# A change to a kernel

A Trainium2 kernel in raw Bass. Each change is traced through the code before it is run; then its result is given, and at the end why.

## The inputs

From the reference program:

~~~python
kernel_name = 'mk_gnn_ffn_d1_gnn_r8_331f6f'
~~~

The reference program's inputs, by name, type and shape:

~~~text
x: float32 [1250, 512]
src: int32 [21250]
dst: int32 [21250]
L0_gnn_W1: float32 [512, 2048]
L0_gnn_b1: float32 [2048]
L0_gnn_W2: float32 [2048, 512]
L0_gnn_b2: float32 [512]
L0_ffn_wg: float32 [512, 16]
L0_ffn_w0: float32 [16, 512, 1024]
L0_ffn_w1: float32 [16, 512, 1024]
L0_ffn_wo: float32 [16, 1024, 512]
~~~

## The kernel

This version passes the check below. Parts that the changes do not touch are left out, as marked.

~~~python
from contextlib import ExitStack
import concourse.bass as bass
from concourse import mybir
F32 = mybir.dt.float32
F32R = mybir.dt.float32r
F16 = mybir.dt.float16
BF16 = mybir.dt.bfloat16
I32 = mybir.dt.int32
ALU = mybir.AluOpType
ACT = mybir.ActivationFunctionType
AX_X = mybir.AxisListType.X
P = 128
# ... lines 13 to 15 left out
SLOTS = 224
SB = SLOTS - P
NO_NODE = 1300
def gnn_moe_kernel(nc, x, src, dst, W1, b1, W2, b2, wg, w0, w1, wo, out):
    N, D = x.shape
    H = W1.shape[1]
    NE = src.shape[0]
    X, _, M = w0.shape
    NT = -(-N // P)
    NP = NT * P
    LAST = N - (NT - 1) * P
    KT, HT, MT = D // P, H // P, M // P
    G = D // GROUP
    ET = -(-NE // P)
# ... lines 30 to 44 left out
    BMAX = (2 * N + X * SLOTS) // SLOTS
    NIDX = BMAX + 1
    NCH = [(0, 512), (512, 512), (1024, NP - 1024)]
    CCH = [(0, 512), (512, 512), (1024, N - 1024)]
    ZC = 256
    NZ = NP // ZC
    HQ = 2
    HG = HT // HQ
# ... lines 53 to 60 stand in the diff
        def sem(name):
            return ctx.enter_context(nc.semaphore(name))
# ... lines 63 to 65 left out
        def at(name, offset, shape, dt=F32):
            return nc.alloc_sbuf_tensor_at(name, shape, dt, offset=arena_base + offset)
# ... lines 68 to 86 left out
        lo_c = at("lo_c", 75744, [P, EC])
        key_c = at("key_c", 76448, [P, EC])
# ... lines 89 to 95 stand in the diff
        key_a = at("key_a", 107520, [P, 2, P])
        key_f = at("key_f", 108544, [P, 2, P])
        junk = at("junk", 109568, [P, 2, D])
        xs_r = at("xs_r", 105472, [P, NT, D], F32R)
        xs_l = at("xs_l", 125952, [P, NT, D], F32R)
# ... lines 101 to 120 left out
        xt = at("xt", 51200, [P, NT, D])
# ... lines 122 to 124 left out
        xn2 = at("xn2", 83968, [P, 2, D])
        xnT = at("xnT", 79872, [P, 2, D])
        LW = NT * X
        gate = at("gate", 71680, [P, 9, LW])
# ... lines 129 to 136 left out
        raw = [at(f"raw{i}", offset, [P, KT * 512])
               for i, offset in enumerate((146432, 154624, 162816, 130048, 138240, 71680))]
        xT_r = at("xT_r", 171008, [P, KT, SLOTS], F32R)
        xT_top = xT_r.bitcast(BF16)
        xT_l = at("xT_l", 85760, [P, KT, SLOTS], BF16)
        hT_r = at("hT_r", 174592, [P, MT, SLOTS], F32R)
        hT_top = hT_r.bitcast(BF16)
# ... lines 144 to 153 stand in the diff
        ident = sb("ident", [P, P])
        minus_half = sb("minus_half", [P, 16])
# ... lines 156 to 159 left out
        run_table = sb("run_table", [1, NW], I32)
# ... lines 161 to 165 left out
        dinv = sb("dinv", [P, NT])
# ... lines 167 to 175 left out
        tok = sb("tok", [P, NT])
        routed = sb("routed", [P, (NT + 1) * X], F16)
        upper_h = sb("upper_h", [P, P], F16)
# ... lines 179 to 188 stand in the diff
        bef = sb("bef", [1, 34])
        block_tokens = sb("block_tokens", [1, 32], I32)
        tokens_f = sb("tokens_f", [1, 32])
        over_f = sb("over_f", [1, 32])
        width_f = sb("width_f", [1, 2, 32])
# ... lines 194 to 208 stand in the diff
        dve = sem("dve")
        lo_ready, lo_turned = sem("lo_ready"), sem("lo_turned")
# ... lines 211 to 215 left out
        any_ready, any_free = sem("any_ready"), sem("any_free")
        ln_summed, ln_negated, ln_centred, ln_squared = (sem(n) for n in ("ln_summed", "ln_negated", "ln_centred", "ln_squared"))
        c_built, ct_done = sem("c_built"), sem("ct_done")
        any_built, any_taken = sem("any_built"), sem("any_taken")
# ... lines 220 to 249 left out
        st_xn = [sem("st_xn0"), sem("st_xn1")]
        exp_in = sem("exp_in")
        exp_out = sem("exp_out")
        routes = sem("routes")
# ... lines 254 to 260 stand in the diff
        xT_done = sem("xT_done")
        ld_raw = [sem(f"ld_raw{i}") for i in range(6)]
        rounded = [sem(f"rounded{i}") for i in range(6)]
        rested = [sem(f"rested{i}") for i in range(6)]
        xT_round = sem("xT_round")
        wo_used = sem("wo_used")
        g_ps, u_ps = sem("g_ps"), sem("u_ps")
        silu_done = sem("silu_done")
        h_done = sem("h_done")
        h_round = sem("h_round")
# ... lines 271 to 281 stand in the diff
        def rows(w, half):
            return lambda e: w[bass.ds(e, 1), half * HM:(half + 1) * HM, :].rearrange("o (j p) d -> p (o j) d", p=P)
        W0A, W1A, W0B, W1B, WOA, WOB = range(6)
        PLACE = ((0, 0), (1, 0), (0, 1), (1, 1), (2, 0), (2, 1))
        SOURCE = (columns(w0, 0), columns(w1, 0), columns(w0, 1), columns(w1, 1), rows(wo, 0), rows(wo, 1))
        PAIRS = MT // 2
        NARROW = 64
        REL_CONSTS, SEL_CONSTS, WINDOW_CONSTS, CONSTS = 6, 11, 16, 21
# ... lines 290 to 297 left out
        def _(sp):
            sp.wait_ge(edge_pad, 1)
            for q, e in ((2, dst), (0, src)):
                sp.dma_start(erow[:, q, :], e[0:P * P].rearrange("(j p) -> j p", p=P)).then_inc(ld_edge, 16)
                sp.dma_start(erow[0:EFULL, q + 1, :],
                             e[P * P:(P + EFULL) * P].rearrange("(j p) -> j p", p=P)).then_inc(ld_edge, 16)
                if EREST:
                    sp.dma_start(erow[EFULL:EFULL + 1, q + 1, 0:EREST],
                                 e[(P + EFULL) * P:NE].rearrange("(a p) -> a p", a=1)).then_inc(ld_edge, 16)
            sp.wait_ge(x_pad, 1)
            sp.dma_start(x_in[:, 0:NT - 1, :], x[0:(NT - 1) * P, :].rearrange("(t p) d -> p t d", p=P)).then_inc(ld_x, 16)
            sp.dma_start(x_in[0:LAST, NT - 1, :], x[(NT - 1) * P:N, :]).then_inc(ld_x, 16)
# ... lines 310 to 318 stand in the diff
            sp.wait_ge(xs_ready, NT)
            load_group(0)
            with sp.Fori(0, HG - 1) as g:
                sp.wait_ge(w1_rest, g + 1)
                sp.wait_ge(w2_rest, g + 1)
                load_group(g + 1)
            def reload(t):
                n = P if t < NT - 1 else LAST
                sp.dma_start(x_re[0:n, t % 4, :], x[t * P:t * P + n, :]).then_inc(ld_xre[t % 4], 16)
            sp.wait_ge(y_split, NT)
            for t in range(4):
                reload(t)
            sp.wait_ge(y_ps, HG * NT + 1)
            def load(piece, e):
                sp.dma_start(raw[piece][:, :].rearrange("p (k m) -> p k m", m=512), SOURCE[piece](e)).then_inc(ld_raw[piece], 16)
            for piece in (W0A, W1A, W0B):
                load(piece, 0)
# ... lines 336 to 349 stand in the diff
                    sp.wait_ge(rested[piece], b + 1)
                    load(piece, own)
            with sp.Fori(0, last_block) as b:
                load_down(b)
                nxt = sp.value_load(block_expert[0:1, bass.ds(b + 1, 1)], min_val=0, max_val=X - 1)
                for piece in (W0A, W1A, W0B, W1B):
# ... lines 356 to 366 stand in the diff
            g.memset(erow[:, :, :], NO_NODE).then_inc(edge_pad, 1)
            for edge, base in ((wlo, 0), (whi, W - 1)):
                g.iota(edge[:, :], pattern=[[W, NW]], base=base, channel_multiplier=0,
                       allow_small_or_imprecise_dtypes=True).then_inc(consts, 1)
            g.memset(upper_h[:, :], 1.0).then_inc(consts, 1)
            pool.wait_ge(consts, 3)
            g.affine_select(out=upper_h[:, :], in_=upper_h[:, :], compare_op=ALU.is_ge, fill=0.0, base=-1,
                            pattern=[[1, P]], channel_multiplier=-1).then_inc(consts, 1)
            g.memset(ones_h[:, :], 1.0).then_inc(consts, 1)
            g.iota(jcol_h[:, :], pattern=[[P, 2]], base=0, channel_multiplier=1,
                   allow_small_or_imprecise_dtypes=True).then_inc(consts, 1)
            g.iota(six[:, :], pattern=[[1, U]], base=-int(FAR), channel_multiplier=0,
                   allow_small_or_imprecise_dtypes=True).then_inc(consts, 1)
            g.memset(ident[:, :], 0.0).then_inc(consts, 1)
            pool.wait_ge(consts, 8)
            g.affine_select(out=ident[:, :], in_=ident[:, :], compare_op=ALU.not_equal, fill=1.0, base=0,
                            pattern=[[-1, P]], channel_multiplier=1).then_inc(consts, 1)
            g.iota(jcol[:, :], pattern=[[P, 2]], base=0, channel_multiplier=1,
                   allow_small_or_imprecise_dtypes=True).then_inc(consts, 1)
            g.iota(woff[:, :], pattern=[[SPREAD, NW], [0, U]], base=0, channel_multiplier=0,
                   allow_small_or_imprecise_dtypes=True).then_inc(consts, 1)
            g.iota(iota_h[:, :], pattern=[[1, HW]], base=1, channel_multiplier=0,
                   allow_small_or_imprecise_dtypes=True).then_inc(consts, 1)
            pool.wait_ge(consts, 12)
            g.tensor_copy(ident_h[:, :], ident[:, :]).then_inc(consts, 1)
            g.memset(oh_lo[:, ET:EC, :], 0.0).then_inc(consts, 1)
            g.iota(limit[0:1, 0:WHOLE], pattern=[[PACE, WHOLE]], base=LEAD - U, channel_multiplier=0,
                   allow_small_or_imprecise_dtypes=True).then_inc(consts, 1)
            g.memset(limit[0:1, WHOLE:NW], float(EC)).then_inc(consts, 1)
            g.memset(ones[:, :], 1.0).then_inc(consts, 1)
            g.memset(valid[:, :], 1.0).then_inc(consts, 1)
            g.memset(minus_half[:, :], -0.5).then_inc(consts, 1)
            g.iota(c16[:, :], pattern=[[0, NT], [-1, X]], base=X, channel_multiplier=0,
                   allow_small_or_imprecise_dtypes=True).then_inc(consts, 1)
            g.iota(bidx[:, :], pattern=[[1, 32]], base=0, channel_multiplier=0,
                   allow_small_or_imprecise_dtypes=True).then_inc(consts, 1)
            pool.wait_ge(consts, CONSTS)
            g.affine_select(out=valid[:, :], in_=valid[:, :], compare_op=ALU.is_ge, fill=0.0, base=N - 1,
                            pattern=[[-P, NT]], channel_multiplier=-1).then_inc(consts, 1)
# ... lines 406 to 418 stand in the diff
            rsqrt_degrees(0)
            rsqrt(2, small[:, 0, :], small[:, 1, :], NT)
# ... lines 421 to 424 left out
            for t in range(NT):
                rsqrt(t + 5, pow_out[:, t % 2, :], pow_in[:, t % 2, :], G + 1)
# ... lines 427 to 468 stand in the diff
            def add_row(t):
                if t >= 2:
                    act.wait_ge(ln_summed, t - 1)
                s.activation(junk[:, t % 2, :], x_in[:, t, :], ACT.Copy, accum_out=ln_sum[:, t:t + 1]).then_inc(ln_summed, 1)
            def negate():
                act.wait_ge(ln_summed, NT)
                s.activation(ln_neg[:, :], ln_sum[:, :], ACT.Copy, scale=-1.0 / D).then_inc(ln_negated, 1)
# ... lines 476 to 483 left out
            def round_xs(t):
                q = next(q for q, (a, b) in enumerate(CHUNK_TILES) if a <= t < b)
                act.wait_ge(scl_ready, q + 1)
                s.activation(xs_r[:, t, :], x_in[:, t, :], ACT.Copy, scale=scl[:, t:t + 1]).then_inc(xs_round, 1)
            EARLY = 4
            act.wait_ge(consts, CONSTS)
            s.activation(ones_r[:, :], ones[:, :], ACT.Copy).then_inc(ones_ready, 1)
# ... lines 491 to 495 left out
            with act.If(is_uneven == 1):
                with act.Fori(0, NW) as w:
                    act.wait_ge(any_built, w + 1)
                    s.activation(CT[:, :, bass.ds(w * W, W)], ps[:, 4, 0:HW].rearrange("p (a n) -> p a n", a=NT),
                                 ACT.Copy).then_inc(any_taken, 1)
# ... lines 501 to 508 left out
            with act.If(is_uneven == 0):
                for w in range(NW):
                    act.wait_ge(c_built, w + 1)
                    s.activation(CTr[:, :, windows_of(w)], ps[:, 4 + w % 2, 0:HW].rearrange("p (a n) -> p a n", a=NT),
                                 ACT.Copy).then_inc(ct_done, 1)
# ... lines 514 to 525 left out
            def round_w1(g):
                act.wait_ge(ld_w1, g * 16 + 16)
                act.wait_ge(z_ps, g * (NZ * HQ) + 1)
                s.activation(W1_r[:, :, :], raw1[:, :, :], ACT.Copy).then_inc(w1_round, 1)
            def round_w2(g):
                act.wait_ge(ld_w2, g * 16 + 16)
                act.wait_ge(y_ps, g * NT + 1)
                s.activation(W2_r[:, :, :], raw2[:, :, :], ACT.Copy).then_inc(w2_round, 1)
# ... lines 534 to 536 left out
            for lo, w in NCH:
                for m in range(KT):
                    act.wait_ge(agg_scaled, n + 1)
                    s.activation(agg_r[:, m, lo:lo + w], agg_f[:, n % 2, 0:w], ACT.Copy).then_inc(agg_round, 1)
                    n += 1
            def take_b1(g):
                s.activation(b1_now[:, :], b1c[:, bass.ds(g * HQ, HQ)], ACT.Copy).then_inc(b1_taken, 1)
                act.wait_ge(b1_taken, g + 1)
            def hidden(g, c):
                for h in range(HQ):
# ... lines 547 to 552 left out
                    s.activation(z_r[:, c % 2, h, :], z_f[:, h, :], ACT.Copy).then_inc(z_round, 1)
# ... lines 554 to 561 left out
            def round_weights(piece, n):
                act.wait_ge(ld_raw[piece], n * 16)
                m, half = PLACE[piece]
                s.activation(w_r[:, m, half, :], raw[piece][:, :], ACT.Copy).then_inc(rounded[piece], 1)
            def round_y(c):
                for t in (2 * c, 2 * c + 1):
                    act.wait_ge(y_done, (HG - 1) * NT + t + 2)
                    s.activation(y_r[:, t, :], yacc[:, t, :], ACT.Copy, scale=dinv[:, t:t + 1]).then_inc(y_round, 1)
# ... lines 570 to 574 left out
            for t in range(NT + 4):
# ... lines 576 to 578 left out
                if t >= 4:
                    act.wait_ge(xnT_ps, t - 3)
                    s.activation(xnT[:, t % 2, :], ps[:, 2 + t % 2, :], ACT.Copy).then_inc(xnT_done, 1)
# ... lines 582 to 585 left out
            s.activation(tops[:, 3, :], tops[:, 2, :], ACT.Exp).then_inc(exp_out, 1)
# ... lines 587 to 589 left out
            last_block = act.value_load(block_expert[0:1, 32:33], min_val=X - 1, max_val=BMAX - 1)
            def take_xT(b):
                act.wait_ge(g_trans, b + 2)
                s.activation(xT_r[:, :, 0:P], ps[:, 0, :].rearrange("p (k n) -> p k n", k=KT), ACT.Copy)
                s.activation(xT_r[:, :, P:SLOTS], ps[:, 1, 0:KT * SB].rearrange("p (k n) -> p k n", k=KT), ACT.Copy).then_inc(xT_round, 1)
            def gate(b, p):
                act.wait_ge(g_ps, b * PAIRS + p + 1)
                s.activation(sil[:, p % 2, :, :], ps[:, 2 + p % 2, 0:2 * SLOTS].rearrange("p (j n) -> p j n", j=2),
                             ACT.Silu).then_inc(silu_done, 1)
# ... lines 599 to 611 stand in the diff
                round_weights(WOA, b + 1)
                round_hidden(b, 0)
                gate(b, 1)
                act.wait_ge(yb_ps, b + 1)
                round_weights(WOB, b + 1)
                round_hidden(b, 1)
                for p, piece in ((2, W0A), (3, W1A)):
                    gate(b, p)
                    if not last:
                        act.wait_ge(u_ps, b * PAIRS + PAIRS // 2)
                        round_weights(piece, b + 2)
                    round_hidden(b, p)
                if not last:
                    take_xT(b + 1)
# ... lines 626 to 637 stand in the diff
            steps = [0]
            def then(ins):
                steps[0] += 1
# ... lines 641 to 649 stand in the diff
            src_i, dst_i = erow[:, 0:2, :], erow[:, 2:4, :]
            for q in range(2):
# ... lines 652 to 654 left out
            v.wait_ge(consts, REL_CONSTS)
            for q in range(2):
                V.tensor_scalar(reach[:, q, :], whi[:, :], spans[:, 0, q:q + 1], None, ALU.is_ge)
            V.tensor_scalar(lo_f[:, :, :], lo_i[:, :, :], 1.0, None, ALU.add).then_inc(lo_ready, 1)
# ... lines 659 to 672 left out
            v.wait_ge(consts, SEL_CONSTS)
            V.tensor_tensor(sel[:, :, :, :].rearrange("p q w i -> p (q w) i"),
                            pos[:, :, :].rearrange("p q w -> p (q w)").unsqueeze(2).broadcast_to([P, 2 * NW, U]),
                            six[:, :].unsqueeze(1).broadcast_to([P, 2 * NW, U]), ALU.is_equal).then_inc(sel_ready, 1)
# ... lines 677 to 682 left out
            v.wait_ge(consts, WINDOW_CONSTS)
# ... lines 684 to 708 left out
            def variances():
                v.wait_ge(ln_squared, NT)
                V.tensor_scalar(small[:, 1, :], ln_sq[:, :], 1.0 / D, LN_EPS, ALU.mult, ALU.add).then_inc(rsqrt_in, 1)
            def make_scl(q):
                a, b = CHUNK_TILES[q]
                v.wait_ge(rsqrt_out, max(DINV_MADE[q], 2))
                V.tensor_tensor(scl[:, a:b], dinv[:, a:b], small[:, 0, a:b], ALU.mult).then_inc(scl_ready, 1)
# ... lines 716 to 743 left out
            with v.Else():
# ... lines 745 to 749 left out
                with v.Fori(0, NW) as w:
                    with v.Fori(0, MAXG) as i:
                        n = w * MAXG + i
                        v.wait_ge(any_free, n + 1)
# ... lines 754 to 787 left out
                V.tensor_copy(W1_b[:, :, :], raw1[:, :, :])
                V.tensor_tensor(W1_l[:, :, :], raw1[:, :, :], W1_r[:, :, :].bitcast(F32), ALU.subtract).then_inc(w1_rest, 1)
# ... lines 790 to 796 stand in the diff
            places = [(m, lo, w) for lo, w in NCH for m in range(KT)]
            def scale(n):
# ... lines 799 to 821 left out
            def add_up(g, c):
                if c == 0:
                    v.wait_ge(yacc_zero, 1)
                for t in (2 * c, 2 * c + 1):
                    v.wait_ge(y_ps, g * NT + (t + 2))
                    V.tensor_tensor(yacc[:, t, :], ps[:, t % 4, :], yacc[:, t, :], ALU.add).then_inc(y_done, 1)
# ... lines 828 to 845 left out
            def take_z(t):
                v.wait_ge(o_ps, t + 1)
                V.scalar_tensor_tensor(zn[:, t % 2, :], ps[:, 4 + t % 3, :], dinv[:, t:t + 1], b2b[:, :], ALU.mult,
                                       ALU.add).then_inc(o_read, 1)
            def make_xn(t):
                if t >= 2:
                    v.wait_ge(st_xn[t % 2], 16 * (t // 2))
# ... lines 853 to 881 left out
            def rest_weights(piece, n):
                m, half = PLACE[piece]
                v.wait_ge(rounded[piece], n)
                V.tensor_tensor(w_l[:, m, half, :], raw[piece][:, :], w_r[:, m, half, :].bitcast(F32),
                                ALU.subtract).then_inc(rested[piece], 1)
# ... lines 887 to 891 left out
            g3 = lambda j: gate[:, j, :].rearrange("p (t e) -> p t e", e=X)
            c3 = c16[:, :].rearrange("p (t e) -> p t e", e=X)
            over = lambda ap: ap.unsqueeze(2).broadcast_to([P, NT, X])
            logits = ps[:, 7, 0:LW]
            for k in range(2):
# ... lines 897 to 900 left out
                then(V.tensor_reduce(tops[:, 7, :], g3(3), AX_X, ALU.max))
                then(V.tensor_tensor(g3(4 + k), c3, over(tops[:, 7, :]), ALU.is_equal))
                if k == 0:
                    then(V.scalar_tensor_tensor(gate[:, 1, :], gate[:, 4, :], -3.0e38, logits, ALU.mult, ALU.add))
            V.tensor_tensor(tops[:, 2, :], tops[:, 1, :], tops[:, 0, :], ALU.subtract).then_inc(exp_in, 1)
            then(V.tensor_tensor(gate[:, 6, :], gate[:, 4, :], gate[:, 5, :], ALU.add))
            V.tensor_tensor(routed[:, 0:LW].rearrange("p (t e) -> p t e", e=X), g3(6), over(valid[:, :]), ALU.mult).then_inc(routes, 1)
            v.wait_ge(exp_out, 1)
# ... lines 909 to 914 stand in the diff
            def to_whole(out, value, tmp):
                then(V.tensor_scalar(tmp, value, ROUND, None, ALU.add))
                then(V.tensor_scalar(out, tmp, -ROUND, None, ALU.add))
            then(V.tensor_scalar(rt[:, 1, :], rt[:, 0, :], 1.0 / SLOTS, 0.5 - 0.5 / SLOTS, ALU.mult, ALU.add))
            to_whole(rt[:, 2, :], rt[:, 1, :], rt[:, 3, :])
            then(V.tensor_scalar(rt[:, 2, :], rt[:, 2, :], 1.0, None, ALU.max))
            by_expert = lambda a: rt[:, a, :].unsqueeze(1).broadcast_to([P, X, X])
            then(V.scalar_tensor_tensor(rt[:, 7, :], rt[:, 0, :], -float(X), rt[:, 8, :], ALU.mult, ALU.add))
# ... lines 923 to 930 left out
            to_whole(part[:, 1, :, :], part[:, 0, :, :], part[:, 2, :, :])
            then(V.scalar_tensor_tensor(part[:, 2, :, :], part[:, 1, :, :], -float(SLOTS), slotf[:, :, :], ALU.mult, ALU.add))
            blocks_of = oh_block[:, :, :].rearrange("p (k t) b -> p k t b", k=2)
            V.tensor_tensor(blocks_of, bidx[:, :].unsqueeze(1).unsqueeze(1).broadcast_to([P, 2, NT, 32]),
                            part[:, 1, :, :].unsqueeze(3).broadcast_to([P, 2, NT, 32]), ALU.is_equal)
            for k in range(2):
                for t in range(NT):
# ... lines 938 to 946 stand in the diff
            V.tensor_tensor(bt, blocks, experts(rt[0:1, 5, :]), ALU.is_ge)
            then(V.tensor_tensor(bt2, blocks, experts(rt[0:1, 4, :]), ALU.is_ge))
            then(V.tensor_tensor(bt2, bt2, bt, ALU.subtract))
            then(V.tensor_tensor(bt, bt2, experts(c16[0:1, 0:X]), ALU.mult))
            then(V.tensor_reduce(bef[0:1, 0:32], bt, AX_X, ALU.add))
            then(V.tensor_scalar(bef[0:1, 0:32], bef[0:1, 0:32], -1.0, float(X), ALU.mult, ALU.add))
# ... lines 953 to 955 left out
            V.tensor_copy(block_expert[0:1, :], bef[0:1, :]).then_inc(blocks_ready, 1)
# ... lines 957 to 970 left out
            V.tensor_copy(block_width[0:1, :], width_f[0:1, 0, :]).then_inc(tokens_known, 1)
            def take_xT(b):
# ... lines 973 to 975 left out
                V.tensor_tensor(xT_l[:, :, P:SLOTS], ps[:, 1, 0:KT * SB].rearrange("p (k n) -> p k n", k=KT),
                                xT_r[:, :, P:SLOTS].bitcast(F32), ALU.subtract).then_inc(xT_done, 1)
# ... lines 978 to 992 stand in the diff
                v.wait_ge(u_ps, b * PAIRS + p + 1)
                v.wait_ge(silu_done, b * PAIRS + p + 1)
                V.tensor_tensor(h_f[:, p % 2, :, :], ps[:, 4 + p % 2, 0:2 * SLOTS].rearrange("p (j n) -> p j n", j=2),
                                sil[:, p % 2, :, :], ALU.mult).then_inc(h_done, 1)
            def rest_hidden(b, p):
                v.wait_ge(h_done, b * PAIRS + p + 3)
# ... lines 999 to 1010 stand in the diff
                    if piece in (WOA, WOB):
                        rest_weights(piece, b + 1)
# ... lines 1013 to 1036 stand in the diff
            pe.wait_ge(consts, REL_CONSTS)
            pe.wait_ge(rel_ready, 1)
            T.matmul(ps[:, 1, 0:NW], upper_h[:, :], rel[:, 0, :], start=True, stop=True)
# ... lines 1040 to 1045 left out
            pe.wait_ge(consts, SEL_CONSTS)
# ... lines 1047 to 1056 left out
            pe.wait_ge(consts, CONSTS)
# ... lines 1058 to 1097 left out
            with pe.If(is_uneven == 1):
# ... lines 1099 to 1101 left out
                with pe.Fori(0, NW) as w:
                    pe.wait_ge(any_taken, w + 1)
# ... lines 1104 to 1106 left out
                    with pe.Fori(0, MAXG) as i:
# ... lines 1108 to 1111 left out
                        last.then_inc(any_free, 1)
                    T.matmul(ps[:, 4, 0:HW], oh_lo[:, ET, :], iota_h[:, :], start=False, stop=True).then_inc(any_built, 1)
                pe.wait_ge(any_taken, NW + 1)
# ... lines 1115 to 1122 left out
            with pe.If(is_uneven == 0):
                for w in range(NW):
                    if w % FETCH == 0:
                        firsts = nc.values_load_multi_w_load_instructions(run_table[0:1, w:w + FETCH], engines=[pe.engine],
                                                                          min_val=0, max_val=ET)[1]
# ... lines 1128 to 1241 left out
            T.matmul(ps[:, 6, 0:(NT + 1) * X].rearrange("p (t e) -> p t e", e=X), ones_h[:, :],
                     routed[:, LW:LW + X].unsqueeze(1).broadcast_to([P, NT + 1, X]), start=False, stop=True).then_inc(rank_ps, 1)
            for j in range(2 * NT):
                pe.wait_ge(place_ready, j + 1)
                T.matmul(ps[:, 7, 0:32], oh_place[:, j, 0:P], oh_block[:, j, :], start=j == 0, stop=j == 2 * NT - 1)
                last = T.matmul(ps[0:SB, 1, 0:32], oh_place[:, j, P:SLOTS], oh_block[:, j, :], start=j == 0, stop=j == 2 * NT - 1)
            last.then_inc(slots_ps, 1)
            def turn_rows(b):
                pe.wait_ge(gath_a, b * 16 + 16)
                for k in range(KT):
                    T.transpose(ps[:, 0, k * P:(k + 1) * P], grow[:, 0, k * P:(k + 1) * P], ident[:, :])
                pe.wait_ge(gath_b, b * 16 + 16)
                for k in range(KT):
                    last = T.transpose(ps[:, 1, k * SB:(k + 1) * SB], grow[0:SB, 1, k * P:(k + 1) * P], ident[0:SB, 0:SB])
                last.then_inc(g_trans, 1)
# ... lines 1257 to 1259 left out
            def expert(b, n_parts):
# ... lines 1261 to 1263 left out
                for p in range(PAIRS):
                    half = p // (PAIRS // 2)
                    if p % (PAIRS // 2) == 0:
                        for piece in ((W0A, W1A), (W0B, W1B))[half]:
                            pe.wait_ge(rested[piece], b + 1)
                    pe.wait_ge(h_done, b * PAIRS + p + 1)
# ... lines 1270 to 1287 left out
                pe.wait_ge(yb_done, b * 2 + 2)
                parts = ((6, 0, P), (7, P, SB))[:n_parts]
                for p in range(PAIRS):
                    half = p // (PAIRS // 2)
                    if p % (PAIRS // 2) == 0:
                        pe.wait_ge(rested[(WOA, WOB)[half]], b + 2)
# ... lines 1294 to 1328 left out
~~~

## The check

Each version is built for the chip and then run in the instruction-level simulator with its race detector on. The run must end, and the outputs must be finite and agree with the reference within bounds. A version can fail by a data race, a semaphore race, a deadlock, NaN or inf, wrong values, a read of memory that it has not written, or a refusal by the build. The simulator fills memory that was never written with NaN and refuses most reads of bytes that still belong to an earlier tile.

## Change 1, to the kernel above

~~~diff
--- before.py
+++ after.py
@@ -53,8 +53,7 @@
     ROUND = 1.5 * 2 ** 23
     assert NT == 10 and KT == 4 and MT == 8 and 0 < EB <= P and NE > 3 * P
     assert MAXG * U >= ET and HW < SPREAD and P % W == 0 and U * P + 1 < 4096 and WHOLE < NW and NW % FETCH == 0
-    xn_rows = nc.dram_tensor("xn_rows", [N, D], F32).ap()
-    y_rows = nc.dram_tensor("y_rows", [BMAX * SLOTS, D], F32).ap()
+    xn_rows = nc.dram_tensor("xn_rows", [N, D + X], F32).ap()
     with ExitStack() as ctx:
         def sb(name, shape, dt=F32):
             return ctx.enter_context(nc.sbuf_tensor(name, shape, dt))
@@ -89,7 +88,6 @@
         erow = at("erow", 77152, [P, 4, P], I32)
         lo_i = at("lo_i", 79200, [P, 2, P], I32)
         hi_i = at("hi_i", 80224, [P, 2, P], I32)
-        zero_row = at("zero_row", 81408, [P, D])
         x_in = at("x_in", 84992, [P, NT, D])
         wn_i = at("wn_i", 105472, [P, 2, P], I32)
         lo_f = at("lo_f", 106496, [P, 2, P])
@@ -144,10 +142,9 @@
         hT_l = at("hT_l", 181760, [P, MT, SLOTS], F32R)
         h_f = at("h_f", 188928, [P, 2, 2, SLOTS])
         sil = at("sil", 92160, [P, 2, 2, SLOTS])
-        grow = at("grow", 95744, [P, 2, D])
-        ysb = at("ysb", 99840, [P, 2, D])
-        low = at("low", 146432, [P, NT, D])
-        ygath = at("ygath", 0, [P, NT, D])
+        grow = at("grow", 95744, [P, 2, D + X])
+        part_sum = at("part_sum", 51200, [P, 2, D])
+        new_sum = at("new_sum", 55296, [P, 2, D])
         z_b = at("z_b", 192512, [P, 2, HQ, ZC], BF16)
         z_f = at("z_f", 194560, [P, 2, ZC])
         assert NZ * ZC == NP and MT * P == 2 * 512 and KT * 512 == (MT // 2) * D
@@ -179,10 +176,8 @@
         ones_h = sb("ones_h", [P, P], F16)
         place = sb("place", [P, SLOTS], F16)
         part = sb("part", [P, 3, 2, NT])
-        weight = sb("weight", [P, 2, NT])
         rt = sb("rt", [P, 10, X])
         slotf = sb("slotf", [P, 2, NT])
-        sloti = sb("sloti", [P, 2, NT], I32)
         tops = sb("tops", [P, 8, NT])
         bidx = sb("bidx", [P, 32])
         block_expert = sb("block_expert", [1, 34], I32)
@@ -194,15 +189,17 @@
         ends_f = sb("ends_f", [1, 2])
         block_width = sb("block_width", [1, 32], I32)
         part_ends = sb("part_ends", [1, 2], I32)
-        idx_all = sb("idx_all", [P, 2, NIDX], I32)
+        claim = sb("claim", [P, 3, 2, NIDX])
+        idx_all = sb("idx_all", [P, NIDX, 4], I32)
         credit = sb("credit", [P, 16])
         table_load = sb("table_load", [P, 1])
-        held = sb("held", [P, 3])
+        held = sb("held", [P, 4])
         idx_now = sb("idx_now", [P, 2], I32)
+        idx_sum = sb("idx_sum", [P, 4], I32)
+        share = sb("share", [P, 2])
+        share_next = sb("share_next", [P, 2])
         ps = ctx.enter_context(nc.psum_tensor("ps", [P, 8, 512], F32))
         consts = sem("consts")
-        zero_set = sem("zero_set")
-        y_zeroed = sem("y_zeroed")
         edge_pad, x_pad = sem("edge_pad"), sem("x_pad")
         ld_edge, ld_x, ld_w1, ld_w2, ld_small = (sem(n) for n in ("ld_edge", "ld_x", "ld_w1", "ld_w2", "ld_small"))
         ld_xre = [sem(f"ld_xre{i}") for i in range(4)]
@@ -254,7 +251,8 @@
         rank_ps = sem("rank_ps")
         slots_ready = sem("slots_ready")
         blocks_ready, tokens_known = sem("blocks_ready"), sem("tokens_known")
-        place_ready, slots_ps, rows_known = sem("place_ready"), sem("slots_ps"), sem("rows_known")
+        place_ready, slots_ps = sem("place_ready"), sem("slots_ps")
+        gates_ready, st_gates, st_x2 = sem("gates_ready"), sem("st_gates"), sem("st_x2")
         idx_ready = sem("idx_ready")
         gath_a, gath_b = sem("gath_a"), sem("gath_b")
         g_trans = sem("g_trans")
@@ -271,11 +269,8 @@
         h_split = sem("h_split")
         yb_ps = sem("yb_ps")
         yb_done = sem("yb_done")
-        st_ya, st_yb = sem("st_ya"), sem("st_yb")
-        low_got, low_added = sem("low_got"), sem("low_added")
-        high_got = [sem(f"high_got{t}") for t in range(NT)]
-        comb = sem("comb")
-        st_out = sem("st_out")
+        sum_idx, share_taken, share_ready = sem("sum_idx"), sem("share_taken"), sem("share_ready")
+        sum_got, sum_put = sem("sum_got"), sem("sum_put")
         HM = M // 2
         def columns(w, half):
             return lambda e: w[bass.ds(e, 1), :, half * HM:(half + 1) * HM].rearrange("o (k p) m -> p (o k) m", p=P)
@@ -310,9 +305,6 @@
             sp.dma_start(b1c[:, :], b1.rearrange("(h p) -> p h", p=P), allow_slow_non_contiguous=True).then_inc(ld_small, 16)
             sp.dma_start(b2b[:, :], b2.rearrange("(a d) -> a d", a=1).broadcast_to([P, D])).then_inc(ld_small, 16)
             sp.dma_start(wgs[:, :, :], wg.rearrange("(k p) e -> p k e", p=P)).then_inc(ld_small, 16)
-            sp.wait_ge(zero_set, 1)
-            sp.dma_start(y_rows[(X - 1) * SLOTS:BMAX * SLOTS, :].rearrange("(p j) d -> p j d", p=SLOTS // 2),
-                         zero_row[0:SLOTS // 2, :].unsqueeze(1).broadcast_to([SLOTS // 2, 2 * (BMAX - X + 1), D])).then_inc(y_zeroed, 16)
             def load_group(g):
                 sp.dma_start(raw1[:, :, :], W1[:, bass.ds(g * (HQ * P), HQ * P)].rearrange("(k p) h -> p k h", p=P)).then_inc(ld_w1, 16)
                 sp.dma_start(raw2[:, :, :], W2[bass.ds(g * (HQ * P), HQ * P), :].rearrange("(h p) d -> p h d", p=P)).then_inc(ld_w2, 16)
@@ -336,14 +328,20 @@
             for t in range(NT):
                 sp.wait_ge(xn_done, t + 1)
                 n = P if t < NT - 1 else LAST
-                sp.dma_start(xn_rows[t * P:t * P + n, :], xn2[0:n, t % 2, :]).then_inc(st_xn[t % 2], 16)
+                sp.dma_start(xn_rows[t * P:t * P + n, 0:D], xn2[0:n, t % 2, :]).then_inc(st_xn[t % 2], 16)
+                sp.dma_start(out[t * P:t * P + n, :], xt[0:n, t, :]).then_inc(st_x2, 16)
                 if t + 4 < NT:
                     reload(t + 4)
             sp.wait_ge(o_ps, NT)
             load(W1B, 0)
+            sp.wait_ge(gates_ready, 1)
+            gates = gate[:, 1, :].rearrange("p (t e) -> p t e", e=X)
+            sp.dma_start(xn_rows[0:(NT - 1) * P, D:D + X].rearrange("(t p) e -> p t e", p=P), gates[:, 0:NT - 1, :]).then_inc(st_gates, 16)
+            sp.dma_start(xn_rows[(NT - 1) * P:N, D:D + X], gates[0:LAST, NT - 1, :]).then_inc(st_gates, 16)
             sp.wait_ge(blocks_ready, 1)
             last_block = sp.value_load(block_expert[0:1, 32:33], min_val=X - 1, max_val=BMAX - 1)
-            sp.wait_ge(rows_known, 1)
+            sp.wait_ge(tokens_known, 1)
+            sp.wait_ge(st_gates, 32)
             def load_down(b):
                 own = sp.value_load(block_expert[0:1, bass.ds(b, 1)], min_val=0, max_val=X - 1)
                 for piece in (WOA, WOB):
@@ -356,11 +354,6 @@
                     sp.wait_ge(rested[piece], b + 1)
                     load(piece, nxt)
             load_down(last_block)
-            for t in range(NT):
-                sp.wait_ge(comb, t + 1)
-                n = P if t < NT - 1 else LAST
-                sp.dma_start(out[t * P:t * P + n, :], xt[0:n, t, :]).then_inc(st_out, 16)
-            sp.wait_ge(st_out, 16 * NT)
         @block.gpsimd
         def _(pool):
             g = nc.gpsimd
@@ -406,13 +399,16 @@
             def rsqrt(n, where, value, width):
                 pool.wait_ge(rsqrt_in, n)
                 g.tensor_tensor(where, value, minus_half[:, 0:width], ALU.pow).then_inc(rsqrt_out, 1)
-            g.iota(tok[:, :], pattern=[[P, NT]], base=0, channel_multiplier=1,
+            g.iota(tok[:, :], pattern=[[P, NT]], base=1, channel_multiplier=1,
                    allow_small_or_imprecise_dtypes=True).then_inc(consts, 1)
             g.iota(place[:, :], pattern=[[1, SLOTS]], base=0, channel_multiplier=0,
                    allow_small_or_imprecise_dtypes=True).then_inc(consts, 1)
             g.memset(routed[:, :], 0.0).then_inc(consts, 1)
             pool.wait_ge(consts, CONSTS + 4)
             g.tensor_tensor(tok[:, :], tok[:, :], valid[:, :], ALU.mult).then_inc(consts, 1)
+            g.memset(claim[:, :, :, :], 0.0).then_inc(consts, 1)
+            g.memset(share_next[:, :], 0.0).then_inc(consts, 1)
+            pool.wait_ge(consts, CONSTS + 7)
             def rsqrt_degrees(q):
                 a, b = CHUNK_TILES[q]
                 rsqrt(DINV_MADE[q], dinv[:, a:b], deg[:, a:b], b - a)
@@ -427,42 +423,57 @@
             rsqrt(NT + 5, pow_out[:, :, G], pow_in[:, :, G], 2)
             def hold(c):
                 g.tensor_tensor(held[:, c:c + 1], ones[:, 0:1], ones[:, 0:1], ALU.mult)
+            def rows_at(table, idx, a):
+                n = P if a == 0 else SB
+                return dict(in_=table, out_offset=None, in_offset=bass.IndirectOffsetOnAxis(ap=idx[0:n, a:a + 1], axis=0))
             def fetch(b):
                 pool.wait_ge(g_trans, b + 1)
-                g.tensor_copy(idx_now[:, 0:1], idx_all[:, 0, bass.ds(b, 1)]).then_inc(idx_ready, 1)
-                g.tensor_copy(idx_now[0:SB, 1:2], idx_all[0:SB, 1, bass.ds(b, 1)]).then_inc(idx_ready, 1)
-                pool.wait_ge(idx_ready, b * 2 + 2)
+                g.tensor_copy(idx_now[:, :], idx_all[:, bass.ds(b, 1), 0:2].rearrange("p o c -> p (o c)")).then_inc(idx_ready, 1)
+                pool.wait_ge(idx_ready, b + 1)
                 hold(0)
-                g.indirect_dma_start(out=grow[:, 0, :], out_offset=None, in_=xn_rows,
-                                     in_offset=bass.IndirectOffsetOnAxis(ap=idx_now[:, 0:1], axis=0)).then_inc(gath_a, 16)
-                g.indirect_dma_start(out=grow[0:SB, 1, :], out_offset=None, in_=xn_rows,
-                                     in_offset=bass.IndirectOffsetOnAxis(ap=idx_now[0:SB, 1:2], axis=0)).then_inc(gath_b, 16)
+                g.indirect_dma_start(out=grow[:, 0, :], **rows_at(xn_rows, idx_now, 0)).then_inc(gath_a, 16)
+                g.indirect_dma_start(out=grow[0:SB, 1, :], **rows_at(xn_rows, idx_now, 1)).then_inc(gath_b, 16)
+            def take_share(b):
+                own = pool.value_load(block_expert[0:1, bass.ds(b, 1)], min_val=0, max_val=X - 1)
+                pool.wait_ge(g_trans, b + 2)
+                g.tensor_copy(share_next[:, 0:1], grow[:, 0, bass.ds(own + D, 1)]).then_inc(share_taken, 1)
+                g.tensor_copy(share_next[0:SB, 1:2], grow[0:SB, 1, bass.ds(own + D, 1)]).then_inc(share_taken, 1)
+                pool.wait_ge(share_taken, b * 2 + 2)
+            def use_share(b):
+                g.tensor_copy(share[:, :], share_next[:, :]).then_inc(share_ready, 1)
+            def fetch_sums(b):
+                g.tensor_copy(idx_sum[:, :], idx_all[:, bass.ds(b, 1), :].rearrange("p o c -> p (o c)")).then_inc(sum_idx, 1)
+                pool.wait_ge(sum_idx, b + 1)
+                hold(1)
+                g.indirect_dma_start(out=part_sum[:, 0, :], **rows_at(out, idx_sum, 0)).then_inc(sum_got, 16)
+                g.indirect_dma_start(out=part_sum[0:SB, 1, :], **rows_at(out, idx_sum, 1)).then_inc(sum_got, 16)
+            def put_sums(b):
+                for a, n in ((0, P), (1, SB)):
+                    pool.wait_ge(yb_done, b * 2 + 3 + a)
+                    hold(2 + a)
+                    g.indirect_dma_start(out=out, out_offset=bass.IndirectOffsetOnAxis(ap=idx_sum[0:n, 2 + a:3 + a], axis=0),
+                                         in_=new_sum[0:n, a, :], in_offset=None, bounds_check=N - 1, oob_is_err=False).then_inc(sum_put, 16)
             pool.wait_ge(slots_ready, 1)
             pool.wait_ge(st_xn[0], 16 * (NT // 2))
             pool.wait_ge(st_xn[1], 16 * (NT // 2))
+            pool.wait_ge(st_gates, 32)
             fetch(0)
+            pool.wait_ge(st_x2, 16 * NT)
+            pool.wait_ge(slots_ready, 2)
+            fetch_sums(0)
             pool.wait_ge(blocks_ready, 1)
             last_block = pool.value_load(block_expert[0:1, 32:33], min_val=X - 1, max_val=BMAX - 1)
-            with pool.Fori(0, last_block + 1) as b:
-                fetch(b + 1)
-            pool.wait_ge(rows_known, 1)
-            for piece in (W0A, W1A, W0B):
-                pool.wait_ge(rested[piece], last_block + 1)
-            pool.wait_ge(st_ya, last_block * 16 + 16)
-            pool.wait_ge(st_yb, last_block * 16 + 16)
-            hold(1)
-            for t in range(NT):
-                n = P if t < NT - 1 else LAST
-                g.indirect_dma_start(out=low[0:n, t, :], out_offset=None, in_=y_rows,
-                                     in_offset=bass.IndirectOffsetOnAxis(ap=sloti[0:n, 0, t:t + 1], axis=0)).then_inc(low_got, 16)
-            pool.wait_ge(u_ps, last_block * PAIRS + PAIRS)
-            pool.wait_ge(st_ya, last_block * 16 + 32)
-            pool.wait_ge(st_yb, last_block * 16 + 32)
-            hold(2)
-            for t in range(NT):
-                n = P if t < NT - 1 else LAST
-                g.indirect_dma_start(out=ygath[0:n, t, :], out_offset=None, in_=y_rows,
-                                     in_offset=bass.IndirectOffsetOnAxis(ap=sloti[0:n, 1, t:t + 1], axis=0)).then_inc(high_got[t], 16)
+            take_share(0)
+            use_share(0)
+            fetch(1)
+            with pool.Fori(0, last_block) as b:
+                take_share(b + 1)
+                fetch(b + 2)
+                put_sums(b)
+                use_share(b + 1)
+                pool.wait_ge(sum_put, b * 32 + 32)
+                fetch_sums(b + 1)
+            put_sums(last_block)
         @block.scalar
         def _(act):
             s = nc.scalar
@@ -599,13 +610,6 @@
             def round_hidden(b, p):
                 act.wait_ge(h_done, b * PAIRS + p + 3)
                 s.activation(hT_r[:, 2 * p:2 * p + 2, :], h_f[:, p % 2, :, :], ACT.Copy).then_inc(h_round, 1)
-            def store_rows(b):
-                act.wait_ge(yb_ps, b + 2)
-                act.wait_ge(st_ya, b * 16 + 16)
-                s.activation(ysb[:, 0, :], ps[:, 6, :], ACT.Copy).then_inc(yb_done, 1)
-                act.wait_ge(yb_done, b * 2 + 4)
-                act.dma_start(y_rows[bass.ds(b * SLOTS, P), :], ysb[:, 0, :]).then_inc(st_ya, 16)
-                act.dma_start(y_rows[bass.ds(b * SLOTS + P, SB), :], ysb[0:SB, 1, :]).then_inc(st_yb, 16)
             def expert(b, last):
                 gate(b, 0)
                 act.wait_ge(wo_used, b + 1)
@@ -626,12 +630,13 @@
                     act.wait_ge(u_ps, b * PAIRS + PAIRS)
                     for piece in (W0B, W1B):
                         round_weights(piece, b + 2)
-                store_rows(b)
             take_xT(0)
             s.activation(table_load[:, 0:1], dinv[:, 0:1], ACT.Silu)
             with act.Fori(0, last_block) as b:
                 expert(b, False)
             expert(last_block, True)
+            act.wait_ge(sum_put, last_block * 32 + 32)
+            s.activation(table_load[:, 0:1], dinv[:, 0:1], ACT.Copy)
         @block.vector
         def _(v):
             V = nc.vector
@@ -641,9 +646,8 @@
                 ins.then_inc(dve, 1)
                 v.wait_ge(dve, steps[0])
             V.memset(x_in[:, NT - 1, :], 0.0).then_inc(x_pad, 1)
-            V.memset(zero_row[:, :], 0.0).then_inc(zero_set, 1)
             V.memset(st6[:, :, :], 0.0).then_inc(h_done, 2)
-            for j, (free, n) in enumerate(((any_free, 1), (any_taken, 1), (g_trans, 1), (yb_done, 2), (st_ya, 16), (st_yb, 16),
+            for j, (free, n) in enumerate(((any_free, 1), (any_taken, 1), (g_trans, 1), (yb_done, 2),
                                             (y_done, 1), (wo_used, 1), (yb_ps, 1), (rested[WOA], 1), (rested[WOB], 1), (z_ps, 1), (z_done, 2), (y_ps, 1))):
                 V.memset(credit[:, j:j + 1], 0.0).then_inc(free, n)
             v.wait_ge(ld_edge, 16 * (6 if EREST else 4))
@@ -790,7 +794,6 @@
             def rest_w2(g):
                 v.wait_ge(w2_round, g + 1)
                 V.tensor_tensor(W2_l[:, :, :], raw2[:, :, :], W2_r[:, :, :].bitcast(F32), ALU.subtract).then_inc(w2_rest, 1)
-            v.wait_ge(y_zeroed, 16)
             rest_w1(0)
             rest_w2(0)
             v.wait_ge(dinv_rows, 3)
@@ -909,6 +912,9 @@
             then(V.tensor_scalar(tops[:, 4, :], tops[:, 3, :], 1.0, None, ALU.add))
             then(V.reciprocal(tops[:, 5, :], tops[:, 4, :]))
             then(V.tensor_tensor(tops[:, 6, :], tops[:, 5, :], tops[:, 3, :], ALU.mult))
+            V.tensor_tensor(g3(2), g3(4), over(tops[:, 5, :]), ALU.mult)
+            then(V.tensor_tensor(g3(3), g3(5), over(tops[:, 6, :]), ALU.mult))
+            V.tensor_tensor(g3(1), g3(2), g3(3), ALU.add).then_inc(gates_ready, 1)
             chosen = gate[:, 4:6, :]
             v.wait_ge(rank_ps, 1)
             then(V.tensor_copy(rt[:, 0, :], ps[:, 6, LW:LW + X]))
@@ -938,9 +944,14 @@
                     V.tensor_scalar(oh_place[:, k * NT + t, :], place[:, :], part[:, 2, k, t:t + 1], tok[:, t:t + 1],
                                     ALU.is_equal, ALU.mult).then_inc(place_ready, 1)
             v.wait_ge(slots_ps, 1)
-            V.tensor_copy(idx_all[:, 0, :], ps[:, 7, 0:NIDX])
-            V.tensor_copy(idx_all[0:SB, 1, :], ps[0:SB, 1, 0:NIDX]).then_inc(slots_ready, 1)
+            V.tensor_copy(claim[:, 0, 0, :], ps[:, 7, 0:NIDX])
+            then(V.tensor_copy(claim[0:SB, 0, 1, :], ps[0:SB, 1, 0:NIDX]))
+            table = lambda c: idx_all[:, :, 2 * c:2 * c + 2].rearrange("p n c -> p c n")
+            V.tensor_scalar(table(0), claim[:, 0, :, :], -1.0, 0.0, ALU.add, ALU.max).then_inc(slots_ready, 1)
             then(V.tensor_tensor(rt[:, 5, :], rt[:, 4, :], rt[:, 2, :], ALU.add))
+            V.tensor_scalar(claim[:, 1, :, :], claim[:, 0, :, :], 0.0, N + 1.0, ALU.is_equal, ALU.mult)
+            then(V.tensor_scalar(claim[:, 2, :, :], claim[:, 0, :, :], -1.0, None, ALU.add))
+            V.tensor_tensor(table(1), claim[:, 1, :, :], claim[:, 2, :, :], ALU.add).then_inc(slots_ready, 1)
             bt, bt2 = btab[:, :, :], btab2[:, :, :]
             blocks = bidx[0:1, :].unsqueeze(2).broadcast_to([1, 32, X])
             experts = lambda row: row.unsqueeze(1).broadcast_to([1, 32, X])
@@ -978,15 +989,6 @@
             take_xT(0)
             for piece in (W0B, W1B):
                 rest_weights(piece, 1)
-            then(V.tensor_tensor(part[:, 0, 0, :], slotf[:, 0, :], slotf[:, 1, :], ALU.is_lt))
-            then(V.tensor_scalar(part[:, 0, 1, :], part[:, 0, 0, :], -1.0, 1.0, ALU.mult, ALU.add))
-            V.tensor_tensor(part[:, 1, 0, :], slotf[:, 0, :], slotf[:, 1, :], ALU.min)
-            V.tensor_tensor(part[:, 1, 1, :], slotf[:, 0, :], slotf[:, 1, :], ALU.max)
-            for k in range(2):
-                V.tensor_tensor(part[:, 2, 0, :], tops[:, 5, :], part[:, 0, k, :], ALU.mult)
-                then(V.tensor_tensor(part[:, 2, 1, :], tops[:, 6, :], part[:, 0, 1 - k, :], ALU.mult))
-                then(V.tensor_tensor(weight[:, k, :], part[:, 2, 0, :], part[:, 2, 1, :], ALU.add))
-            V.tensor_copy(sloti[:, :, :], part[:, 1, :, :]).then_inc(rows_known, 1)
             v.wait_ge(blocks_ready, 1)
             last_block = v.value_load(block_expert[0:1, 32:33], min_val=X - 1, max_val=BMAX - 1)
             def gated(b, p):
@@ -999,12 +1001,6 @@
                 v.wait_ge(h_round, b * PAIRS + p + 1)
                 V.tensor_tensor(hT_l[:, 2 * p:2 * p + 2, :], h_f[:, p % 2, :, :], hT_r[:, 2 * p:2 * p + 2, :].bitcast(F32),
                                 ALU.subtract).then_inc(h_split, 1)
-            def add_low():
-                for t in range(NT):
-                    n = P if t < NT - 1 else LAST
-                    v.wait_ge(low_got, 16 * NT)
-                    V.scalar_tensor_tensor(xt[0:n, t, :], low[0:n, t, :], weight[0:n, 0, t:t + 1], xt[0:n, t, :], ALU.mult,
-                                           ALU.add).then_inc(low_added, 1)
             def expert(b, last):
                 for p, piece in enumerate((WOA, WOB, W0A, W1A)):
                     gated(b, p)
@@ -1013,24 +1009,19 @@
                     elif not last:
                         rest_weights(piece, b + 2)
                     rest_hidden(b, p)
-                if last:
-                    add_low()
-                else:
+                if not last:
                     take_xT(b + 1)
                     for piece in (W0B, W1B):
                         rest_weights(piece, b + 2)
                 v.wait_ge(yb_ps, b + 2)
-                v.wait_ge(st_yb, b * 16 + 16)
-                V.tensor_copy(ysb[0:SB, 1, :], ps[0:SB, 7, :]).then_inc(yb_done, 1)
+                v.wait_ge(share_ready, b + 1)
+                v.wait_ge(sum_got, b * 32 + 32)
+                for a, n in ((0, P), (1, SB)):
+                    V.scalar_tensor_tensor(new_sum[0:n, a, :], ps[0:n, 6 + a, :], share[0:n, a:a + 1], part_sum[0:n, a, :],
+                                           ALU.mult, ALU.add).then_inc(yb_done, 1)
             with v.Fori(0, last_block) as b:
                 expert(b, False)
             expert(last_block, True)
-            for t in range(NT):
-                n = P if t < NT - 1 else LAST
-                v.wait_ge(low_added, t + 1)
-                v.wait_ge(high_got[t], 16)
-                V.scalar_tensor_tensor(xt[0:n, t, :], ygath[0:n, t, :], weight[0:n, 1, t:t + 1], xt[0:n, t, :], ALU.mult,
-                                       ALU.add).then_inc(comb, 1)
         @block.tensor
         def _(pe):
             T = nc.tensor
~~~

### Trace

Step 1. Hunks in order.
- `xn_rows` becomes `[N, D + X]`; `y_rows` goes.
- `zero_row` goes. `grow` widens to `D + X`. `ysb`, `low`, `ygath` go. `part_sum` sits at 51200 and `new_sum` at 55296.
- `weight`, `sloti` go; `claim`, a new `idx_all`, `idx_sum`, `share`, `share_next` come; `held` grows to 4.
- Semaphores: the zeroing, `rows_known`, `st_ya`/`st_yb`, low/high/comb group goes; `gates_ready`, `st_gates`, `st_x2`, `sum_*`, `share_*` come.
- SP stores `xt` to `out` early, stores gates, and waits `tokens_known` instead of `rows_known`.
- Pool: `tok` has base 1, plus two memsets, and the share, gather and scatter loop.
- ACT loses `store_rows` and waits `sum_put` at the end.
- DVE: credits, gates, index tables, and the fused sum from banks 6 and 7.

Step 2. Index values. Are empty slots told apart from token 0? `tok` is (token+1)*valid, so a claim is 0 when empty, else token+1 (at most 1250). `table(0)` is `max(claim-1, 0)`: 0 for empty, otherwise the token. `table(1)` is `(claim==0)*(N+1) + claim-1`: N for empty, otherwise the token. The scatter has `bounds_check=N - 1, oob_is_err=False`, so index N is dropped. Token 0 has claim 1 and gives 0 in both tables.

Step 3. Who writes `claim` before it is read? Pool clears all of it; DVE copies `claim[:, 0, 0, :]` on 128 partitions and `claim[0:SB, 0, 1, :]`. Partitions 96..127 of the second part stay 0. Is the memset ordered before DVE's copy? The consts after CONSTS are valid, tok iota, place, routed, tok product, claim, share_next: seven, matching `pool.wait_ge(consts, CONSTS + 7)`. Every `rsqrt_out` increment follows that wait, and DVE waits on `rsqrt_out` in `make_scl`, long before `slots_ps`. Ordered.

Step 4. `idx_all` handoff. Pool's `fetch(0)` needs `slots_ready` 1 and reads bytes 0..7 of row 0; DVE is then writing columns 2:4, starting at byte 8. Disjoint. `fetch_sums(0)` waits `slots_ready` 2. `table(1)` reads claim rows 1 and 2; the `then` on row 2 waits for the later of two DVE operations on one strict FIFO queue. Row 1 was issued before it.

Step 5. Table bounds. The loop ends with `fetch(b + 2)` at b = last_block-1, so index last_block+1, at most BMAX = NIDX-1. In range.

Step 6. Gates. `g3(2)` and `g3(3)` are one-hots times `tops` 5 and 6; the `then` covers both and `g3(1)` adds them. SP stores columns D:D+X for 9 full tiles plus LAST rows, so all N rows. Raw buffer 5 also starts at 71680; can WOB's load overwrite `gate` during that store? `sp.wait_ge(st_gates, 32)` precedes `load_down(0)`, and 32 is the full count of two DMAs. DVE's uses of `gate` end before `tokens_known`; the removed weight code used only `part`, `tops` and `slotf`. Whether left-out lines rewrite `gate[:, 1]` cannot be seen.

Step 7. `grow` ends at 95744 + 2*(D+X)*4. With D = 512, each added expert costs 8 bytes past 99840, the start of the removed `ysb`. A temporary may sit there in lines 129 to 136, which are left out. No printed tensor starts there and is live at the first gather; `x_in` covers it only earlier.

Step 8. `part_sum` and `new_sum` cover 51200..59391, which is `xt` tiles 0..3. The store of `xt` follows `xn_done` t+1, and the first gather into `part_sum` follows `pool.wait_ge(st_x2, 16 * NT)`. DVE writes `new_sum` only after `sum_got` 32. Since `xt` was live through the expert loop, nothing printed competes there.

Step 9. Semaphores by hand. The credit makes `g_trans` 1; `turn_rows(0)` makes 2. Pool: `fetch(0)` at 1, `fetch_sums(0)`, `take_share(0)` at 2, `use_share(0)` gives `share_ready` 1, `fetch(1)` at 2. Trip 0: `take_share(1)` at 3, `fetch(2)` at 3, `put_sums(0)` at `yb_done` 3 and 4, `use_share(1)`, `sum_put` 32, `fetch_sums(1)`. DVE for block 0 wants `share_ready` 1 and `sum_got` 32, both already issued. Can `take_share(1)` starve it? It needs `turn_rows(1)`, whose gather `fetch(1)` is out; DVE itself needs that turn in `take_xT(1)` before its sum. No cycle. Trip 5 waits `g_trans` 8, `yb_done` 13 and 14, `sum_put` 192. The last trip issues `fetch_sums(last_block)`, and the final `put_sums` waits 2*last_block+3 and +4. ACT closes on last_block*32+32, two DMAs per block.

Step 10. Reuse inside the loop.
- `grow`: `fetch(b+2)` follows the `share_taken` wait and the turn.
- `share`: rewritten after `yb_done` for b, so DVE has read it.
- `part_sum`, `idx_sum`: rewritten after `sum_put` reaches (b+1)*32.
- `new_sum`: DVE needs `sum_got` of the next block, issued after that same wait.
- Banks 6 and 7: PE waits `yb_done` b*2+2; the credit of 2 plus two per block matches.

Step 11. Read-modify-write of `out`. The Trainium skill's DMA page says a DMA reading what an earlier one wrote must wait on its completion semaphore, and that repeated scatter indices lose writes. The gather of b+1 follows the full `sum_put`. Within one block all rows belong to one expert, and a token picks two different experts, so indices are unique across both parts. The two scatters are unordered but hit disjoint rows. Would an indirect access count as the whole tensor? The before version gathered low rows of `y_rows` with only earlier blocks' stores awaited, while ACT stored the last block, and passed; that suggests real addresses are compared.

Step 12. Operand rules. `scalar_tensor_tensor` reads one PSUM tensor, one SBUF tensor and an SBUF scalar, all from partition 0, and writes fp32 SBUF. Pool touches only SBUF. A block narrowed to one part leaves old finite data in bank 7; those slots have scatter index N and are dropped. `share_next[SB:P, 1]` was cleared, so copying the whole of it reads nothing unwritten.

Step 13. Space. NIDX is 28, so `claim` adds 672 bytes and `idx_all` 224, less `weight` and `sloti`; some hundreds of bytes in all. The total cannot be formed from the printed lines. More semaphores go than come.

Step 14. Nothing printed fails. The riskiest new access is the gather from `out` after the previous scatter, closed by `pool.wait_ge(sum_put, b * 32 + 32)`. Remaining doubt is the unseen layout beside the widened `grow` and how the detector views the paired scatters. The forecast is a pass.

Verdict before the run: it passes the check (chance of passing: 76 in 100).

### Result

The version passed the check. It also gave the right result on a Trainium2 chip.

## Why change 1 passed

A near version read memory that it had not written, or went out of bounds:

~~~text
RuntimeError: Attempt to read data for sbuf tensor share_next (id: 139) accessed memory that's partially uninitialized
~~~

From that version to this one:

~~~diff
--- before.py
+++ after.py
@@ -355,5 +355,4 @@
                     load(piece, nxt)
             load_down(last_block)
-            sp.wait_ge(sum_put, last_block * 32 + 32)
         @block.gpsimd
         def _(pool):
@@ -409,4 +408,6 @@
             g.tensor_tensor(tok[:, :], tok[:, :], valid[:, :], ALU.mult).then_inc(consts, 1)
             g.memset(claim[:, :, :, :], 0.0).then_inc(consts, 1)
+            g.memset(share_next[:, :], 0.0).then_inc(consts, 1)
+            pool.wait_ge(consts, CONSTS + 7)
             def rsqrt_degrees(q):
                 a, b = CHUNK_TILES[q]
@@ -447,9 +448,8 @@
                 g.indirect_dma_start(out=part_sum[:, 0, :], **rows_at(out, idx_sum, 0)).then_inc(sum_got, 16)
                 g.indirect_dma_start(out=part_sum[0:SB, 1, :], **rows_at(out, idx_sum, 1)).then_inc(sum_got, 16)
-            def put_sums(b, last):
+            def put_sums(b):
                 for a, n in ((0, P), (1, SB)):
                     pool.wait_ge(yb_done, b * 2 + 3 + a)
-                    if not last:
-                        hold(2 + a)
+                    hold(2 + a)
                     g.indirect_dma_start(out=out, out_offset=bass.IndirectOffsetOnAxis(ap=idx_sum[0:n, 2 + a:3 + a], axis=0),
                                          in_=new_sum[0:n, a, :], in_offset=None, bounds_check=N - 1, oob_is_err=False).then_inc(sum_put, 16)
@@ -470,9 +470,9 @@
                 take_share(b + 1)
                 fetch(b + 2)
-                put_sums(b, False)
+                put_sums(b)
                 use_share(b + 1)
                 pool.wait_ge(sum_put, b * 32 + 32)
                 fetch_sums(b + 1)
-            put_sums(last_block, True)
+            put_sums(last_block)
         @block.scalar
         def _(act):
@@ -636,4 +636,6 @@
                 expert(b, False)
             expert(last_block, True)
+            act.wait_ge(sum_put, last_block * 32 + 32)
+            s.activation(table_load[:, 0:1], dinv[:, 0:1], ACT.Copy)
         @block.vector
         def _(v):
~~~

The copy `g.tensor_copy(share[:, :], share_next[:, :])` reads both columns on all 128 partitions. `take_share` fills column 0 on all of them, but column 1 only on `share_next[0:SB, 1:2]`, and `SB = SLOTS - P` is 96. Partitions 96 to 127 of column 1 get data from one line alone, `g.memset(share_next[:, :], 0.0).then_inc(consts, 1)`.

The near version lacked that memset and the wait after it, and its run stopped with "sbuf tensor share_next (id: 139) accessed memory that's partially uninitialized". The message names no instruction; the full copy in `use_share` is the reader, since the change itself adds `share_next` and this is its only read. The rule, no read of unwritten bytes, comes from the message and the check.

`pool.wait_ge(consts, CONSTS + 7)` orders the memset before the later Pool work: four increments up to `routed`, then the `tok` product, `claim` and `share_next` make seven. The 32 cleared values never reach the sum, since DVE reads `share[0:n, a:a + 1]` with n = `SB` for the second part.

The running sum in `out` holds because the first gather follows `pool.wait_ge(st_x2, 16 * NT)` and each later one follows `pool.wait_ge(sum_put, b * 32 + 32)`, two full DMA increments per block. The Trainium skill's DMA page asks for that completion wait.

The trace in hindsight. The forecast was right. Step 12 decided it: "`share_next[SB:P, 1]` was cleared", which is the line the near version lacked; step 3 counted the seven increments.



Steps 6 and 7 rested on left-out lines, step 11 on a guess drawn from the earlier version's gathers, and step 13 left the total open. The pass settles for this check that the layout beside `grow` fits, that the build has room, and that the two unordered scatters of a block are accepted. The chip's right result was reported separately.

To carry over. When a change copies a whole small tile that was filled for only some partitions, check that another write, ordered before the copy, covers the remaining partitions of each column.
